# A change to a kernel

A Trainium2 kernel in raw Bass. Each change is traced through the code before it is run; then its result is given, and at the end why.

## The inputs

From the reference program:

~~~python
kernel_name = 'mk_xattn_ffn_d2_seqx_r4_9d0046'
~~~

The reference program's inputs, by name, type and shape:

~~~text
x: float32 [2, 512, 1024]
ctx_4096: float32 [2, 1024, 1024]
L0_xattn_wq: float32 [1024, 1024]
L0_xattn_wk: float32 [256, 1024]
L0_xattn_wv: float32 [256, 1024]
L0_xattn_wo: float32 [1024, 1024]
L0_xattn_ln_w: float32 [1024]
L0_ffn_W_base: float32 [1024, 1024]
L0_ffn_b_base: float32 [1024]
L0_ffn_W_router: float32 [8, 1024]
L0_ffn_A: float32 [8, 16, 1024]
L0_ffn_B: float32 [8, 1024, 16]
L1_xattn_Wq: float32 [1024, 4096]
L1_xattn_Wk: float32 [1024, 512]
L1_xattn_Wv: float32 [1024, 512]
L1_xattn_Wo: float32 [4096, 1024]
L1_ffn_A_w: float32 [512, 1024]
L1_ffn_B_w: float32 [1024, 512]
L1_ffn_Wq_w: float32 [16, 1024]
L1_ffn_keys: float32 [64, 16]
~~~

## The kernel

This version passes the check below. Parts that the changes do not touch are left out, as marked.

~~~python
from contextlib import ExitStack
import concourse.bass as bass
from concourse import mybir
F32 = mybir.dt.float32
F32R = mybir.dt.float32r
ALU = mybir.AluOpType
ACT = mybir.ActivationFunctionType
X = mybir.AxisListType.X
ds = bass.ds
P = 128
B, T, D = 2, 512, 1024
S = 1024
DC = D // P
TT = T // P
H0, KV0, HD0 = 32, 8, 32
R0 = H0 // KV0
# ... lines 17 to 19 left out
C0, C1 = S // P, S1 // P
# ... lines 21 to 35 left out
G_KV0, G_Q0, G_WO0, G_K1, G_A0, G_BASE, G_B0, G_V1 = 0, 8, 16, 24, 32, 33, 41, 42
# ... lines 37 to 41 left out
UT = C0 // 2
GT = R0 * UT
NT0 = KV0 * GT
VR, VW = 2 * HD0, 3 * HD0 + 1
NK0 = 3 * HD0
# ... lines 47 to 49 left out
NACC = 96
# ... lines 51 to 58 left out
NST = len(STAGE)
ST_K0, ST_K1, ST_V1, ST_KV1 = 0, 4, 12, 20
PT1 = 3
# ... lines 62 to 68 stand in the diff
    ctx = ExitStack()
    with ctx:
        def sb(name, shape, dt, stack=ctx):
            return stack.enter_context(nc.sbuf_tensor(name, shape, dt))
        def sem(name):
            return ctx.enter_context(nc.semaphore(name))
        k0s = nc.dram_tensor("k0s", [B, 2, KV0 * HD0, S], F32).ap()
        k1s = nc.dram_tensor("k1s", [B, 2, KV1, P, S1], F32).ap()
        sum0s = nc.dram_tensor("sum0s", [B, KV0, R0 * T], F32).ap()
        inv0s = nc.dram_tensor("inv0s", [B, KV0, R0 * T], F32).ap()
# ... lines 79 to 88 left out
        ah = sb("ah", [P, 2, T], F32R)
        al = sb("al", [P, 2, T], F32R)
        sgh, sgl = ah, al
        ident = sb("ident", [P, P], F32)
# ... lines 93 to 104 left out
        rs = sb("rs", [P, 2, TT, R0], F32)
        rinv = sb("rinv", [P, 2, TT, R0], F32)
        pv = sb("pv", [P, TT, 14], F32)
        m8 = sb("m8", [P, TT, 8], F32)
        rp = sb("rp", [P, TT, 8], F32)
# ... lines 110 to 124 stand in the diff
            v0h = sb("v0h", [P, C0, KV0 * HD0], F32R, part)
            v0l = sb("v0l", [P, C0, KV0 * HD0], F32R, part)
            with ExitStack() as inner:
                ch = sb("ch", [P, DC, S], F32R, inner)
                cl = sb("cl", [P, DC, S], F32R, inner)
                craw = sb("craw", [P, 2, S], F32, inner)
                stx = sb("stx", [P, 4, T], F32R, inner)
            with ExitStack() as inner:
                kp = sb("kp", [P, 3, S], F32R, inner)
                qp = sb("qp", [P, 2, R0, T], F32R, inner)
# ... lines 135 to 143 stand in the diff
            pl1 = sb("pl1", [P, PT1, T], F32R, part)
            k1h = sb("k1h", [P, S1], F32R, part)
            k1l = sb("k1l", [P, S1], F32R, part)
            v1h = sb("v1h", [P, C1, P], F32R, part)
            v1l = sb("v1l", [P, C1, P], F32R, part)
            q1h = sb("q1h", [P, 2, T], F32R, part)
            q1l = sb("q1l", [P, 2, T], F32R, part)
            rb1 = sb("rb1", [P, T], F32, part)
        with ExitStack() as part:
            bias_sb = sb("bias_sb", [P, D], F32, part)
            gwide0 = sb("gwide0", [P, TT, P], F32, part)
            logT = sb("logT", [P, T], F32, part)
        with ExitStack() as part:
# ... lines 157 to 163 left out
        ps = ctx.enter_context(nc.psum_tensor("ps", [P, 8, 512], F32))
# ... lines 165 to 168 left out
        SB0 = 0
        OB0 = (6, 7)
        st_bank = lambda u: 2 + 2 * (u % 2)
# ... lines 172 to 203 left out
        q_packed = [[sem(f"q_packed{i}{j}") for j in range(R0)] for i in range(2)]
        k_packed = [sem(f"k_packed{i}") for i in range(2)]
        kv_landed = sem("kv_landed")
        m_packed = [sem(f"m_packed{i}") for i in range(2)]
        vw_ready = sem("vw_ready")
        ones_laid = sem("ones_laid")
        s0_ready = sem("s0_ready")
# ... lines 211 to 221 stand in the diff
        sum0_stored = [sem(f"sum0_stored{i}") for i in range(2)]
        sum0_landed = sem("sum0_landed")
        inv0_done = sem("inv0_done")
# ... lines 225 to 244 left out
        dve_steps = sem("dve_steps")
# ... lines 246 to 254 left out
        def unit1(b, h, j):
            return b * NU + h * R1 + j
        def tile0(b, g, j, u):
# ... lines 258 to 267 stand in the diff
            return b * H1 + h * R1 + j
        ROUTER, ROUTED, LOW0, GATE0, ZB0, GATE1 = 0, 5, 6, 7, 1, (0, 5, 6, 7)
        NLN, NFP, NFA, NFD = 5, 6, 4, 11
# ... lines 271 to 302 left out
        def _(sp):
            def wait(semaphore, value):
                sp.wait_ge(semaphore, value)
                sp.sem_inc(sp_steps, 1)
# ... lines 307 to 313 left out
            with sp.Fori(0, B) as b:
                def load_g(w, src, cols=D, extra=0):
                    wait(g_lo, b * NG + extra + (w + 1))
                    sp.dma_start(graw[:, w % 2, 0:cols], src).then_inc(g_landed[w % 2], 16)
# ... lines 318 to 320 left out
                def rows(w, c, lo=0, n=D):
                    return w[c * P:(c + 1) * P, lo:lo + n]
# ... lines 323 to 330 left out
                for c in range(DC):
                    load_g(G_KV0 + c, rows(w_kv0, c, 0, 512), 512)
                    load_ctx(0, c)
                    if c == 1:
                        wait(out_stored, b * (TT * 16) + 16)
                        sp.dma_start(x[:, :, :], x_in[ds(b, 1)].rearrange("a (t p) d -> p (a t) d", p=P)).then_inc(x_landed, 16)
                def store(i, acc, dst_h, dst_l):
                    wait(acc_evac, b * NACC + (acc + 2))
                    high, low = stage(i)
                    sp.dma_start(dst_h, high.bitcast(F32)).then_inc(st_done[STAGE[i]], 16)
                    sp.dma_start(dst_l, low.bitcast(F32)).then_inc(st_done[STAGE[i]], 16)
                def wait_stores(first, last):
                    for slot in sorted(set(STAGE[first:last])):
                        wait(*stored(b, max(i for i in range(first, last) if STAGE[i] == slot)))
# ... lines 345 to 348 left out
                def v1_dst(part, c):
                    return v1s[ds(b, 1), part, c].rearrange("a p n -> p (a n)")
                load_g(G_Q0, wq0_tile(0))
                load_g(G_Q0 + 1, wq0_tile(1))
                for i in range(4):
                    store(ST_K0 + i, A_KV0 + i, k0_dst(0, i), k0_dst(1, i))
                load_g(G_Q0 + 2, wq0_tile(2))
                load_g(G_Q0 + 3, wq0_tile(3))
                def pack_k(g):
                    for r in range(3):
                        sp.dma_start(kp[r * HD0:(r + 1) * HD0, g % 3, :].bitcast(F32),
                                     k0s[ds(b, 1), r // 2, g * HD0:(g + 1) * HD0, :].rearrange("a p s -> p (a s)")).then_inc(k_packed[g % 2], 16)
                def pack_q(g, j):
                    for r in range(3):
# ... lines 363 to 372 stand in the diff
                def load_sums(g):
                    wait(sum0_stored[0], sum0_count(b, g, 2))
                    wait(sum0_stored[1], sum0_count(b, g, 3))
                    sp.dma_start(sum0[:, :], sum0s[ds(b, 1), g, :].rearrange("a (p n) -> (a p) n", p=P)).then_inc(sum0_landed, 16)
                def store_inverses(g):
                    wait(inv0_done, b * KV0 + g + 1)
                    sp.dma_start(inv0s[ds(b, 1), g, :].rearrange("a (p n) -> (a p) n", p=P), inv0[:, :]).then_inc(inv0_stored, 16)
                def load_inverses(g):
                    wait(inv0_stored, b * (KV0 * 16) + (g + 1) * 16)
                    if g > 0:
                        wait(act0_done, b * KV0 + g)
                    for j in range(R0):
                        sp.dma_start(rb0[j * HD0:(j + 1) * HD0, :],
                                     inv0s[ds(b, 1), g, j * T:(j + 1) * T].to_broadcast([HD0, T])).then_inc(rb0_landed, 16)
                wait_stores(ST_K0, ST_K1)
                wait(acc_evac, b * NACC + (A_KV0 + 9))
                pack_k(0)
                pack_k(1)
                wait(acc_evac, b * NACC + (A_Q0 + 2))
                for j in range(R0):
                    pack_q(0, j)
                load_g(G_Q0 + 4, wq0_tile(4))
                wait(acc_evac, b * NACC + (A_Q0 + 3))
                for j in range(R0):
                    pack_q(1, j)
                for g in range(5, KV0):
                    load_g(G_Q0 + g, wq0_tile(g))
                load_g(G_WO0, rows(wo0, 0))
# ... lines 401 to 436 stand in the diff
                for c in range(4, DC):
                    load_g(G_WO0 + c, rows(wo0, c))
                    load_ctx(1, c - 2)
                load_ctx(1, 6)
                load_g(G_K1, rows(w_kv1, 0, 0, 512), 512)
                load_ctx(1, 7)
                for c in range(1, DC):
                    load_g(G_K1 + c, rows(w_kv1, c, 0, 512), 512)
                load_g(G_A0, a0.rearrange("(c p) n -> p c n", p=P))
                load_g(G_BASE, rows(wbase, 0))
# ... lines 447 to 455 left out
                def load_k1(h, lo, hi):
                    for part, dst in ((0, k1h), (1, k1l)):
                        sp.dma_start(dst[:, lo:hi].bitcast(F32), k1s[ds(b, 1), part, ds(h, 1), :, lo:hi].rearrange("a h p s -> p (a h s)")).then_inc(kv_landed, 16)
                def load_v1(h, lo, hi):
                    for part, dst in ((0, v1h), (1, v1l)):
                        sp.dma_start(dst[:, lo:hi, :].bitcast(F32), v1s[ds(b, 1), part, lo:hi, :, ds(h * HD1, HD1)].rearrange("a c p n -> p (a c) n")).then_inc(kv_landed, 16)
# ... lines 462 to 482 left out
                def head_weights(h, more):
                    for j in range(1, R1):
                        load_q(head1(b, h, j), wq1_tile(h * R1 + j))
                    for c in range(DC):
                        if c == 4 and more:
                            load_q(head1(b, h + 1, 0), wq1_tile((h + 1) * R1))
                            wait(s_ready, tile1(b, h + 1, 0, 0))
                            load_k1(h + 1, 0, S)
                            load_k1(h + 1, S, S1)
                            wait(p_used, chunk1(b, h + 1, 0, 0) + NUSED)
# ... lines 493 to 498 left out
                for c in range(DC):
                    load_g(G_Z + c, rows(aw, c, 0, N1), N1)
                for c in range(ZB):
                    load_g(G_BW + c, rows(bw, c))
                for t in range(TT):
                    wait(acc_evac, b * NACC + (A_BW + 2 * t + 3))
                    sp.dma_start(out[ds(b, 1), t * P:(t + 1) * P].rearrange("a p d -> p (a d)"), x[:, t, :]).then_inc(out_stored, 16)
            sp.wait_ge(out_stored, B * (TT * 16) + 16)
        @block.tensor
        def _(pe):
            def mm3(o, wh, wl, mh, ml, start, stop, check=True):
                pe.matmul(o, wh, mh, start=start, stop=False, skip_group_check=not check)
                pe.matmul(o, wh, ml, start=False, stop=False, skip_group_check=not check)
                return pe.matmul(o, wl, mh, start=False, stop=stop, skip_group_check=not check)
# ... lines 513 to 519 stand in the diff
                    pe.wait_ge(acc_evac, b * NACC + (n + 1))
                def gemm(w0, extra, acc, chunks, before=None):
                    n = len(chunks)
                    for c in range(n):
                        s = (w0 + c) % 2
                        for wait in chunks[c][0]:
                            wait()
                        pe.wait_ge(g_lo, G(b, w0 + c) + extra)
                        first, last = c == 0, c == n - 1
                        for k in range(8):
                            if first and before is not None:
                                before(k)
                            for o, wh, wl, mh, ml, opens, check in chunks[c][1](c, s, k):
                                mm = mm3(o, wh, wl, mh, ml, first and opens, last, check)
                            if k == 7:
                                mm.then_inc(g_used, 1)
                            elif last:
                                mm.then_inc(acc_done, 1)
                def evacuated(n, extra=0):
                    def wait(k):
                        pe.wait_ge(acc_evac, b * NACC + extra + (n + k + 2))
                    return wait
# ... lines 542 to 553 left out
                def transpose_x(p, before=None):
                    for t in range(TT):
                        pe.wait_ge(xn_ready, b * (4 * TT) + (p * TT + t + 1))
                        for c in range(DC):
                            if t == 0 and before is not None:
                                before(c)
                            tr = pe.transpose(ps[:, c, t * P:(t + 1) * P], xn[:, t, c * P:(c + 1) * P], ident[:, :])
                            if t == TT - 1:
                                tr.then_inc(xt_ready, 1)
                def split_x(p):
                    def wait(c):
# ... lines 565 to 590 stand in the diff
                        if g == 0:
                            split_x(0)(c)
                        w = slice(c * P, (c + 1) * P)
# ... lines 594 to 603 stand in the diff
                        pe.wait_ge(qt_lo, head1(b, h, j) + 1)
                        if j >= 3:
                            pe.wait_ge(rb_done, unit1(b, h, j) - 1)
                    for c in cs:
                        mm = mm3(ps[:, q_bank(j), :], qwh[:, c, :], qwl[:, c, :], xh[:, c, :], xl[:, c, :], c == 0, c == DC - 1)
                    if cs[-1] == DC - 1:
                        mm.then_inc(qt_done, 1)
                def transpose_p(bank, e, c, exps):
                    if c == 0:
                        pe.wait_ge(e_done, exps)
                    for t in range(TT):
                        tr = pe.transpose(ps[:, bank, t * P:(t + 1) * P], e[:, t, c * P:(c + 1) * P], ident[:, :])
                    tr.then_inc(t_ready, 1)
                def broadcast_rinv(bank, src, ready, count, u):
                    pe.wait_ge(ready, count)
                    for t in range(TT):
                        tr = pe.transpose(ps[:, bank, t * P:(t + 1) * P], src(t), ident[:, :])
                    tr.then_inc(rb_ready, 1)
# ... lines 622 to 631 stand in the diff
                                       qp[0:NK0 + 2, g % 2, j, :], start=True, stop=True)
                    mm.then_inc(st_ready, 1)
                def pv0(g, j, u):
                    if u == 0:
# ... lines 636 to 666 stand in the diff
                    def bank(c, s, k):
                        w = slice((k // 2) * P, (k // 2 + 1) * P)
# ... lines 669 to 673 left out
                ring_bank = out_bank(lambda c: ah[:, c % 2, :], lambda c: al[:, c % 2, :])
                def output0_read(k):
                    if k in OB0:
                        pe.wait_ge(o0_free, head0(b, KV0 - 1, 2 + OB0.index(k)) + (H0 + 3))
                gemm(G_WO0, 0, A_WO0, [(split_act(X_WO0 + c), ring_bank) for c in range(DC)], output0_read)
# ... lines 679 to 684 left out
                def router(p):
                    for c in range(DC):
                        split_x(p)(c)
                        mm = mm3(ps[:, ROUTER, :], wrh[:, c, :], wrl[:, c, :], xh[:, c, :], xl[:, c, :], c == 0, c == DC - 1)
                    mm.then_inc(ff_pe, 1)
# ... lines 690 to 692 left out
                for c in range(DC):
                    mm = mm3(ps[:, LOW0, :], wa(gh, c), wa(gl, c), xh[:, c, :], xl[:, c, :], c == 0, c == DC - 1)
                    if c == 1:
                        pe.wait_ge(ff_dve, b * NFD + 1)
                        for t in range(TT):
                            tr = pe.transpose(ps[:, ROUTED, t * P:(t + 1) * P], logT[:, t * P:(t + 1) * P], ident[:, :])
                        tr.then_inc(ff_pe, 1)
                mm.then_inc(g_used, 1)
                def banks0_read(k):
# ... lines 702 to 705 left out
                    if k == GATE0:
                        pe.wait_ge(ff_dve, b * NFD + 3)
                        for t in range(TT):
                            tr = pe.transpose(ps[:, GATE0, t * P:(t + 1) * P], gwide0[:, t, :], ident[:, :])
# ... lines 710 to 726 left out
                with pe.Fori(0, KV1) as h:
                    def scores1(j, t):
# ... lines 729 to 733 left out
                        for k in range(3):
                            m = slice(k * 512, (k + 1) * 512)
                            mm = mm3(ps[:, s_bank(j, t) + k, :], q1h[:, j % 2, w], q1l[:, j % 2, w], k1h[:, m], k1l[:, m], True, True)
# ... lines 737 to 784 left out
                for c in range(DC):
                    s = (G_Z + c) % 2
                    pe.wait_ge(g_lo, G(b, G_Z + c))
                    for k in range(ZB):
                        w = slice(k * P, (k + 1) * P)
                        mm = mm3(ps[:, ZB0 + k, :], gh[:, s, w], gl[:, s, w], xh[:, c, :], xl[:, c, :], c == 0, c == DC - 1)
                    mm.then_inc(g_used, 1)
                    if c == 0:
                        pe.wait_ge(ff_dve, b * NFD + 5)
                        for t in range(TT):
                            mm = pe.matmul(ps[:, ROUTED, t * E1:(t + 1) * E1], q16T[:, t * P:(t + 1) * P], keys_sb[:, :], start=True, stop=True)
                        mm.then_inc(ff_pe, 1)
                    if c == 4:
                        pe.wait_ge(ff_dve, b * NFD + 7)
                        for k in range(ZB):
                            for t in range(TT):
                                tr = pe.transpose(ps[:, GATE1[k], t * P:(t + 1) * P], gwide1[:, t, k * P:(k + 1) * P], ident[:, :])
# ... lines 802 to 806 left out
        def _(sc):
            def hi(o, i, scale=1.0):
                return sc.activation(o, i, ACT.Copy, scale=scale)
# ... lines 810 to 816 left out
            with sc.Fori(0, B) as b:
                def g_split(w, extra=0, slots=0):
# ... lines 819 to 821 left out
                    hi(gh[:, w % 2, 0:n], graw[:, w % 2, 0:n]).then_inc(g_hi, 1)
                def q_split(u):
                    sc.wait_ge(q_landed, u * 16 + 16)
                    sc.wait_ge(qt_done, u + 1)
                    hi(qwh[:, :, :], qraw[:, :, :]).then_inc(q_hi, 1)
                def a_split(c, w, extra=0):
                    sc.wait_ge(g_used, G(b, w - 2) + extra)
                    hi(ah[:, c % 2, :], act[:, c, :]).then_inc(a_hi, 1)
                def evac(k, o, phase, w_last):
                    wait_bank(sc, b, phase, k, w_last)
                    hi(o, ps[:, k, :]).then_inc(ev_hi, 1)
                def xt_split(p):
                    for c in range(DC):
                        sc.wait_ge(xt_ready, b * (4 * DC) + (p * DC + c + 1))
                        hi(xh[:, c, :], ps[:, c, :], lnw_sb[:, c:c + 1] if p == 0 else 1.0).then_inc(xt_hi, 1)
                def ctx_split(pas, c):
                    sc.wait_ge(ctx_landed[c % 2], b * (2 * DC * 8) + (pas * DC // 2 + c // 2 + 1) * 16)
                    hi(ch[:, c, :], craw[:, c % 2, :]).then_inc(ctx_hi, 1)
# ... lines 840 to 843 left out
                for k in range(8):
                    evac(k, stage(ST_K0 + k)[0] if k < 4 else v0h[:, 2 * k - 8:2 * k - 6, :].rearrange("p a n -> p (a n)"), F_KV0, G_KV0 + 7)
                g_split(G_Q0 + 1)
# ... lines 847 to 853 stand in the diff
                    sc.wait_ge(g_used, G(b, G_Q0 + g))
                    hi(qh[:, g, :], ps[:, g, :], SCALE0).then_inc(ev_hi, 1)
                    g_split(G_Q0 + g + 2)
                    if g == 5:
                        split_max0(0)
                def q_evac(h, j, o, scale):
                    sc.wait_ge(qt_done, head1(b, h, j) + 2)
                    hi(o, ps[:, q_bank(j), :], scale).then_inc(qt_hi, 1)
                def exp0(g, j, u):
                    n = tile0(b, g, j, u)
# ... lines 864 to 878 stand in the diff
                    sc.wait_ge(t_ready, n + 1)
                    sc.wait_ge(p_used, n + (1 + NUSED - slots))
                    hi(o[:, slot, :], ps[:, bank, :]).then_inc(p_hi, 1)
                def copy_rb(u, o, bank):
                    sc.wait_ge(rb_ready, u + 1)
                    sc.wait_ge(act_done, u + 1)
# ... lines 885 to 897 stand in the diff
                low_out0(KV0 - 1, R0 - 1)
                for c in range(2, DC):
                    g_split(G_WO0 + c)
                    sc.wait_ge(act0_done, b * KV0 + c + 1)
                    a_split(c, G_WO0 + c)
# ... lines 903 to 915 left out
                sc.activation(ex0[:, :, :], comb[:, :, :], ACT.Exp).then_inc(ff_act, 1)
# ... lines 917 to 992 left out
        def _(po):
            po.sem_inc(g_lo, 2)
            po.sem_inc(q_lo, 1)
            po.sem_inc(lo0_pool, NACC)
            po.memset(neghalf[:, :], -0.5).then_inc(pool_c, 1)
            po.memset(ident[:, :], 0.0).then_inc(pool_c, 1)
            po.wait_ge(pool_c, 2)
            po.affine_select(out=ident[:, :], in_=ident[:, :], compare_op=ALU.not_equal, fill=1.0, base=0,
                             pattern=[[-1, P]], channel_multiplier=1).then_inc(const_ready, 1)
            with po.Fori(0, B) as b:
                def lo(o, i, h):
                    return po.tensor_tensor(o, i, h.bitcast(F32), ALU.subtract)
                def g_split(w, extra=0):
                    po.wait_ge(g_hi, b * NG + extra + (w + 1))
                    n = cols_of(w)
                    s = w % 2
                    lo(gl[:, s, 0:n], graw[:, s, 0:n], gh[:, s, 0:n]).then_inc(g_lo, 1)
                def q_split(u):
                    po.wait_ge(q_hi, u + 1)
                    lo(qwl[:, :, :], qraw[:, :, :], qwh[:, :, :]).then_inc(q_lo, 1)
                def inv_root(i):
                    po.wait_ge(ln_dve, b * NLN + (i + 1))
                    po.tensor_tensor(rstd[:, :], ve[:, :], neghalf[:, :], ALU.pow).then_inc(ln_pool, 1)
                def ctx_split(pas, c):
                    po.wait_ge(ctx_hi, b * (2 * DC) + (pas * DC + c + 1))
                    lo(cl[:, c, :], craw[:, c % 2, :], ch[:, c, :]).then_inc(ctx_lo, 1)
                for c in range(DC):
                    g_split(G_KV0 + c)
                    ctx_split(0, c)
                    if c in (3, 5):
# ... lines 1023 to 1033 stand in the diff
                po.sem_inc(pool_steps, 1)
                po.wait_ge(g_lo, G(b, G_Q0 + 3))
                po.sem_inc(pool_steps, 1)
                po.memset(kp[NK0:NK0 + 2, :, :].bitcast(F32), 1.0).then_inc(ones_laid, 1)
                po.wait_ge(ones_laid, b + 1)
# ... lines 1039 to 1051 stand in the diff
                for g in range(KV0):
                    for j in range(R0):
                        for u in range(UT - 1):
                            lo0(g, j, u)
# ... lines 1056 to 1060 left out
                for c in range(2, DC):
                    g_split(G_WO0 + c)
# ... lines 1063 to 1070 left out
                po.wait_ge(xn_ready, b * (4 * TT) + 2 * TT)
                po.wait_ge(bias_landed, b * 16 + 16)
                for t in range(TT):
                    add = po.tensor_tensor(x[:, t, :], x[:, t, :], bias_sb[:, :], ALU.add)
                add.then_inc(bias_added, 1)
# ... lines 1076 to 1089 left out
        @block.vector
        def _(v):
            v.sem_inc(p_lo, NPT)
# ... lines 1093 to 1100 stand in the diff
            for i in range(8 - TOP0):
                v.memset(pv[:, :, E0 + i:E0 + i + 1], -1.0 - i)
                pad = v.memset(rp[:, :, TOP0 + i:TOP0 + i + 1], -1.0 - i)
# ... lines 1104 to 1109 left out
            with v.Fori(0, B) as b:
                links = [0]
                def link(ins):
# ... lines 1113 to 1115 left out
                    v.sem_inc(dve_steps, 1)
                def lo(o, i, h):
                    return v.tensor_tensor(o, i, h.bitcast(F32), ALU.subtract)
# ... lines 1119 to 1154 left out
                def evac(k, i, o, h):
                    v.wait_ge(ev_hi, b * NEV + (i + 1))
                    lo(o, ps[:, k, :], h).then_inc(acc_evac, 1)
                def add_banks(phase, w_last, ph_extra=0, w_extra=0):
                    for k in range(8):
                        wait_bank(v, b, phase, k, w_last, ph_extra, w_extra)
                        xs = x[:, k // 2, (k % 2) * 512:(k % 2 + 1) * 512]
                        v.tensor_tensor(xs, ps[:, k, :], xs, ALU.add).then_inc(acc_evac, 1)
                def added(n):
                    v.wait_ge(acc_evac, b * NACC + (n + 1))
                def a_split(c, i, extra=0):
                    v.wait_ge(a_hi, b * NA + extra + (i + 1))
                    lo(al[:, c % 2, :], act[:, c, :], ah[:, c % 2, :]).then_inc(a_lo, 1)
                v.wait_ge(x_landed, b * 16 + 16)
                norm(0)
                for k in range(8):
                    if k < 4:
                        evac(k, k, *reversed(stage(ST_K0 + k)))
                    else:
# ... lines 1174 to 1195 stand in the diff
                def p_split(n, bank, o, h, slot):
                    v.wait_ge(p_hi, n + 1)
                    lo(o[:, slot, :], ps[:, bank, :], h[:, slot, :]).then_inc(p_lo, 1)
                def invert(u, o, i, exps):
                    v.wait_ge(e_done, exps)
                    v.reciprocal(o, i).then_inc(rinv_done, 1)
                def scale_out(u, o, rb, n):
# ... lines 1203 to 1212 stand in the diff
                                    ALU.add).then_inc(o0_free, 1)
                def invert0(g):
# ... lines 1215 to 1239 stand in the diff
                invert0(KV0 - 1)
                for c in range(2, DC):
                    a_split(c, X_WO0 + c)
                add_banks(F_WO0, G_WO0 + 7)
# ... lines 1244 to 1286 left out
                with v.Fori(0, KV1) as h:
                    def max1(j, t):
                        v.wait_ge(s_ready, tile1(b, h, j, t) + 1)
                        v.tensor_reduce(nmax[:, j % 2, t:t + 1], ps[:, s_bank(j, t):s_bank(j, t) + 3, :].rearrange("p a n -> p (a n)"), X, ALU.max,
                                        negate=True).then_inc(mx_done, 1)
# ... lines 1292 to 1390 left out
~~~

## The check

Each version is built for the chip and then run in the instruction-level simulator with its race detector on. The run must end, and the outputs must be finite and agree with the reference within bounds. A version can fail by a data race, a semaphore race, a deadlock, NaN or inf, wrong values, a read of memory that it has not written, or a refusal by the build. The simulator fills memory that was never written with NaN and refuses most reads of bytes that still belong to an earlier tile.

## Change 1, to the kernel above

~~~diff
--- before.py
+++ after.py
@@ -62,7 +62,9 @@
 NPT = 3
 NUSED = 4
 KVL = 8 * 16
-LAG0, LAG1 = 3, 2
+LAG0, LAG1 = 4, 2
+RP0, RE0 = 4, 2
+NI0 = 2 * GT + 1
 NDV = 34
 def block_program(nc, x_in, ctxT, w_kv0, w_kv1, wq0, wo0, lnw, wbase, bbase, a0, b0, wr0,
                   wq1, wo1, aw, bw, wr1, keysT, out):
@@ -110,15 +112,17 @@
         mr = sb("mr", [P, TT, 14], F32)
         ex0 = sb("ex0", [P, TT, E0], F32)
         comb = sb("comb", [P, TT, E0], F32)
+        half0 = sb("half0", [P, TT, R0, 2], F32)
         nm0 = sb("nm0", [P, TT, R0], F32)
         sum0 = sb("sum0", [P, R0 * T // P], F32)
         inv0 = sb("inv0", [P, R0 * T // P], F32)
         rb0 = sb("rb0", [P, T], F32)
+        nmh, nml = ah[0:R0, 0, :], al[0:R0, 0, :]
         low0 = qraw[:, :, :].rearrange("p (s a) n -> p s (a n)", s=2)
         t4 = sb("t4", [P, 4, TT], F32)
         with ExitStack() as part:
-            ph0 = sb("ph0", [P, UT, 2 * T], F32R, part)
-            pl0 = sb("pl0", [P, UT, 2 * T], F32R, part)
+            ph0 = sb("ph0", [P, RP0, 2 * T], F32R, part)
+            pl0 = sb("pl0", [P, RP0, 2 * T], F32R, part)
         xh = sb("xh", [P, DC, T], F32R)
         xl = sb("xl", [P, DC, T], F32R)
         with ExitStack() as part:
@@ -135,9 +139,9 @@
                 qh = sb("qh", [P, KV0, T], F32R, inner)
                 ql = sb("ql", [P, KV0, T], F32R, inner)
                 vw = sb("vw", [P, 2, C0, VW + 1], F32R, inner)
-                e0 = sb("e0", [P, UT - 1, 2 * T], F32, inner)
-                nmh = sb("nmh", [R0, T], F32R, inner)
-                nml = sb("nml", [R0, T], F32R, inner)
+                vx = sb("vx", [P, 2, 2, VW + 1], F32, inner)
+                e0 = sb("e0", [P, RE0, 2 * T], F32, inner)
+                ex = sb("ex", [P, 2, 2 * T], F32, inner)
         with ExitStack() as part:
             e1 = sb("e1", [P, 2 * TT, S1], F32, part)
             ph1 = sb("ph1", [P, PT1, T], F32R, part)
@@ -211,11 +215,10 @@
         mx0_done = sem("mx0_done")
         nm_turned = sem("nm_turned")
         nm_hi = sem("nm_hi")
-        nm_lo = sem("nm_lo")
+        nm_found = sem("nm_found")
         st_ready = sem("st_ready")
         exp0_done = sem("exp0_done")
         lo0_pool = sem("lo0_pool")
-        lo0_dve = sem("lo0_dve")
         pv0_done = sem("pv0_done")
         low0_out = sem("low0_out")
         o0_free = sem("o0_free")
@@ -258,10 +261,31 @@
             return b * NT0 + (g * GT + j * UT + u)
         def head0(b, g, j):
             return b * H0 + (g * R0 + j)
-        def pool0(b, g, j, u):
-            return b * (H0 * (UT - 1)) + ((g * R0 + j) * (UT - 1) + u)
-        def turned0(i):
-            return i + i // 3 if i < 12 else GT
+        def pool0(b, n):
+            return b * (H0 * (UT - 1)) + (NACC + n + 1)
+        def item0(b, g, k):
+            return b * (KV0 * NI0) + (g * NI0 + k)
+        def item_bank(g, k):
+            return SB0 + (g * NI0 + k) % 2
+        def split0(g, j, u):
+            return (g * R0 + j) * (UT - 1) + u
+        def ahead0(g, i):
+            if i < 10:
+                q, first, second, third = g + 1, [2 * i + 12], [2 * i + 13], []
+            elif i == 10:
+                return [], [(g + 1, 2 * GT)], [(g + 2, 0)] if g + 2 < KV0 else []
+            else:
+                q = g + 2
+                first, second, third = [([], [1], [2]), ([3], [4], [5]), ([6], [7], []), ([8], [9], []), ([10], [11], [])][i - 11]
+            return [[(q, k) for k in ks] if q < KV0 else [] for ks in (first, second, third)]
+        def early0(n):
+            if n < 2 * GT:
+                return [(0, n)]
+            if n == 2 * GT + 1:
+                return [(0, 2 * GT)]
+            if n == 2 * GT + 3:
+                return [(1, 0)]
+            return [(1, n - 2 * GT - 4)] if n > 2 * GT + 4 else []
         def sum0_count(b, g, j):
             return b * (H0 * 8) + (g * R0 + j) // 2 * 16 + 32
         def head1(b, h, j):
@@ -363,10 +387,9 @@
                         sp.dma_start(qp[r * HD0:(r + 1) * HD0, g % 2, j, :].bitcast(F32),
                                      (qh, ql)[r % 2][j * HD0:(j + 1) * HD0, g, :].bitcast(F32)).then_inc(q_packed[g % 2][j], 16)
                 def pack_max(g):
-                    wait(nm_lo, b * KV0 + g + 1)
-                    for j in range(R0):
-                        for r, row in ((0, nmh), (1, nml)):
-                            sp.dma_start(qp[NK0 + r:NK0 + r + 1, g % 2, j, :].bitcast(F32), row[j:j + 1, :].bitcast(F32)).then_inc(m_packed[g % 2], 16)
+                    wait(mx0_done, item0(b, g, 2 * GT) + (4 if g + 1 < KV0 else 3))
+                    for r, row in ((0, nmh), (1, nml)):
+                        sp.dma_start(qp[NK0 + r:NK0 + r + 1, g % 2, :, :].bitcast(F32), row.bitcast(F32)).then_inc(m_packed[g % 2], 16)
                 def store_sum(g, j):
                     wait(low0_out, head0(b, g, j) + 1)
                     sp.dma_start(sum0s[ds(b, 1), g, j * T:(j + 1) * T], low0[VW - 1:VW, j % 2, :]).then_inc(sum0_stored[j % 2], 16)
@@ -401,36 +424,42 @@
                 pack_max(0)
                 load_g(G_WO0 + 1, rows(wo0, 1))
                 wait(acc_evac, b * NACC + (A_Q0 + 9))
+                def next_q(g, j):
+                    if g + 2 < KV0:
+                        wait(st_ready, tile0(b, g, j, UT - 1) + 1)
+                        pack_q(g + 2, j)
                 for g in range(KV0):
                     more, later = g + 1 < KV0, g + 2 < KV0
+                    if g > 0:
+                        next_q(g - 1, 3)
                     if later:
                         if g > 0:
                             wait(st_ready, tile0(b, g, 0, 0))
                         pack_k(g + 2)
                     if g > 0:
+                        store_sum(g - 1, 2)
+                    next_q(g, 0)
+                    if g > 0:
                         store_sum(g - 1, 3)
                         load_sums(g - 1)
-                    for j in range(R0):
-                        if later:
-                            wait(st_ready, tile0(b, g, j, UT - 1) + 1)
-                            pack_q(g + 2, j)
-                        if j == 2 and g == KV0 - 1:
-                            load_g(G_WO0 + 2, rows(wo0, 2))
-                            load_g(G_WO0 + 3, rows(wo0, 3))
-                        if j == 1 and g > 0:
-                            store_inverses(g - 1)
-                            load_inverses(g - 1)
-                        if j == 2 and more:
-                            store_sum(g, 1)
-                            pack_max(g + 1)
-                            store_sum(g, 2)
-                        elif j in (0, 1, 2) and (j != 1 or not more):
-                            store_sum(g, j)
+                    next_q(g, 1)
+                    if g > 0:
+                        store_inverses(g - 1)
+                        load_inverses(g - 1)
+                    store_sum(g, 0)
+                    if more:
+                        pack_max(g + 1)
+                    else:
+                        load_g(G_WO0 + 2, rows(wo0, 2))
+                        load_g(G_WO0 + 3, rows(wo0, 3))
+                    next_q(g, 2)
+                    store_sum(g, 1)
+                store_sum(KV0 - 1, 2)
                 store_sum(KV0 - 1, 3)
                 load_sums(KV0 - 1)
                 store_inverses(KV0 - 1)
                 load_inverses(KV0 - 1)
-                wait(pv0_done, tile0(b, KV0 - 1, R0 - 1, UT - 1) + (1 + UT))
+                wait(pv0_done, tile0(b, KV0 - 1, R0 - 1, UT - 1) + 1)
                 load_ctx(1, 0)
                 load_ctx(1, 1)
                 sp.dma_start(bias_sb[:, :], bbase.rearrange("(a d) -> a d", a=1).to_broadcast([P, D])).then_inc(bias_landed, 16)
@@ -513,7 +542,6 @@
             pe.sem_inc(g_used, 2)
             pe.sem_inc(p_used, NUSED)
             pe.sem_inc(qt_done, 1)
-            pe.sem_inc(pv0_done, UT)
             pe.wait_ge(const_ready, 3)
             with pe.Fori(0, B) as b:
                 def wait_acc(n):
@@ -565,26 +593,29 @@
                         pe.wait_ge(xt_lo, b * (4 * DC) + (p * DC + c + 1))
                     return wait
                 transpose_x(0, evacuated(A_KV0))
-                def max_scores0(g, i):
-                    j, t = i // TT, i % TT
-                    if t == 0:
+                def max_scores0(g, k):
+                    j, t, half = k // (2 * TT), k // 2 % TT, k % 2
+                    if t == 0 and half == 0:
                         pe.wait_ge(q_packed[g % 2][j], b * (KV0 // 2 * 48) + (g // 2 + 1) * 48)
                         if j == 0:
                             pe.wait_ge(k_packed[g % 2], b * (KV0 // 2 * 48) + (g // 2 + 1) * 48)
                             if g == 0:
                                 wait_acc(A_Q0 + 2)
-                            else:
-                                pe.wait_ge(nm_lo, b * KV0 + g)
-                    pe.wait_ge(mx0_done, b * NT0 + (g * GT + i + 1))
-                    for half in range(2):
-                        mm = pe.matmul(ps[:, SB0 + half, :], qp[0:NK0, g % 2, j, t * P:(t + 1) * P],
-                                       kp[0:NK0, g % 3, half * 512:(half + 1) * 512], start=True, stop=True)
-                    mm.then_inc(s0_ready, 1)
+                    pe.wait_ge(mx0_done, item0(b, g, k) + (2 if k == 1 and g > 0 else 1))
+                    pe.matmul(ps[:, item_bank(g, k), :], qp[0:NK0, g % 2, j, t * P:(t + 1) * P],
+                              kp[0:NK0, g % 3, half * 512:(half + 1) * 512], start=True, stop=True).then_inc(s0_ready, 1)
                 def turn_max0(g):
-                    pe.wait_ge(mx0_done, b * NT0 + (g * GT + GT + 1))
+                    pe.wait_ge(mx0_done, item0(b, g, 2 * GT) + 1)
+                    pe.wait_ge(nm_found, b * KV0 + g + 1)
                     for t in range(TT):
-                        tr = pe.transpose(ps[0:R0, SB0, t * P:(t + 1) * P], nm0[:, t, :], ident[:, :])
+                        tr = pe.transpose(ps[0:R0, item_bank(g, 2 * GT), t * P:(t + 1) * P], nm0[:, t, :], ident[:, :])
                     tr.then_inc(nm_turned, 1)
+                def stream0(items):
+                    for g, k in items:
+                        if k < 2 * GT:
+                            max_scores0(g, k)
+                        else:
+                            turn_max0(g)
                 for g in range(KV0):
                     pe.wait_ge(g_lo, G(b, G_Q0 + g))
                     for c in range(DC):
@@ -594,10 +625,8 @@
                         mm = mm3(ps[:, g, :], gh[:, g % 2, w], gl[:, g % 2, w], xh[:, c, :], xl[:, c, :], c == 0, c == DC - 1)
                         if c == DC - 1:
                             mm.then_inc(g_used, 1)
-                        if 2 <= g < 6 and c % 2 == 1:
-                            max_scores0(0, (g - 2) * 4 + c // 2)
-                    if g == 5:
-                        turn_max0(0)
+                        if g >= 2:
+                            stream0(early0((g - 2) * DC + c))
                 def q_project(h, j, cs):
                     if cs[0] == 0:
                         pe.wait_ge(q_lo, head1(b, h, j) + 2)
@@ -622,10 +651,8 @@
                 def scores0(g, j, u):
                     n = tile0(b, g, j, u)
                     if j == 0 and u == 0:
-                        pe.wait_ge(m_packed[g % 2], b * (KV0 // 2 * 128) + (g // 2 + 1) * 128)
+                        pe.wait_ge(m_packed[g % 2], b * (KV0 // 2 * 32) + (g // 2 + 1) * 32)
                     pe.wait_ge(exp0_done, n + GT + 1)
-                    if u == 1:
-                        pe.wait_ge(lo0_dve, head0(b, g, j) + (H0 + 1))
                     for i in range(2):
                         c = 2 * u + i
                         mm = pe.matmul(ps[:, st_bank(u) + i, :], kp[0:NK0 + 2, g % 3, c * P:(c + 1) * P],
@@ -636,31 +663,32 @@
                         pe.wait_ge(o0_free, head0(b, g, j) + (H0 + 1))
                         if j == 0:
                             pe.wait_ge(vw_ready, b * KV0 + g + 1)
+                    o, n = ps[0:VW, OB0[j % 2], :], split0(g, j, u)
                     if u < UT - 1:
-                        pe.wait_ge(lo0_pool, pool0(b, g, j, u) + (NACC + 1))
+                        pe.wait_ge(lo0_pool, pool0(b, n))
                     else:
-                        pe.wait_ge(lo0_dve, head0(b, g, j) + (H0 + 2))
+                        pe.wait_ge(exp0_done, tile0(b, g, j, u) + (GT + 3))
                     for i in range(2):
                         c, m = 2 * u + i, slice(i * T, (i + 1) * T)
-                        pe.matmul(ps[0:VW, OB0[j % 2], :], vw[:, g % 2, c, 0:VW], ph0[:, u, m], start=c == 0, stop=False)
-                        mm = pe.matmul(ps[0:VW, OB0[j % 2], :], vw[:, g % 2, c, 0:VW], pl0[:, u, m], start=False, stop=c == C0 - 1)
+                        if u < UT - 1:
+                            pe.matmul(o, vw[:, g % 2, c, 0:VW], ph0[:, n % RP0, m], start=c == 0, stop=False)
+                            mm = pe.matmul(o, vw[:, g % 2, c, 0:VW], pl0[:, n % RP0, m], start=False, stop=False)
+                        else:
+                            mm = pe.matmul(o, vx[:, g % 2, i, 0:VW], ex[:, j % 2, m], start=False, stop=c == C0 - 1)
                     mm.then_inc(pv0_done, 1)
                 wait_acc(A_Q0 + 8)
                 pe.wait_ge(vw_ready, b * KV0 + 1)
                 pending = []
                 for g in range(KV0):
-                    more = g + 1 < KV0
                     for i in range(GT):
-                        if more and i < 12:
-                            max_scores0(g + 1, turned0(i))
+                        first, second, third = ahead0(g, i) if g + 1 < KV0 else ([], [], [])
+                        stream0(first)
                         scores0(g, i // UT, i % UT)
+                        stream0(second)
                         pending.append((g, i // UT, i % UT))
                         if len(pending) > LAG0:
                             pv0(*pending.pop(0))
-                        if more and i < 12 and i % 3 == 2:
-                            max_scores0(g + 1, turned0(i) + 1)
-                        if more and i == 12:
-                            turn_max0(g + 1)
+                        stream0(third)
                 for step in pending:
                     pv0(*step)
                 def out_bank(sh, sl):
@@ -847,7 +875,7 @@
                 xt_split(0)
                 def split_max0(g):
                     sc.wait_ge(nm_turned, b * KV0 + g + 1)
-                    hi(nmh[:, :], ps[0:R0, SB0, :]).then_inc(nm_hi, 1)
+                    hi(nmh, ps[0:R0, item_bank(g, 2 * GT), :]).then_inc(nm_hi, 1)
                 for i in range(ST_K0, ST_K1):
                     sc.wait_ge(*stored(b, i))
                 for g in range(KV0):
@@ -864,15 +892,21 @@
                     k = st_bank(u)
                     s = ps[:, k:k + 2, :].rearrange("p a n -> p (a n)")
                     sc.wait_ge(st_ready, n + 1)
-                    sc.wait_ge(pv0_done, n + 1)
                     if u < UT - 1:
-                        sc.activation(e0[:, u, :], s, ACT.Exp)
-                        sc.activation(ph0[:, u, :], s, ACT.Exp).then_inc(exp0_done, 1)
+                        m = split0(g, j, u)
+                        if m >= RE0:
+                            sc.wait_ge(lo0_pool, pool0(b, m - RE0))
+                        sc.activation(e0[:, m % RE0, :], s, ACT.Exp)
+                        if m >= RP0:
+                            last = m - RP0
+                            sc.wait_ge(pv0_done, b * NT0 + (last // (UT - 1) * UT + last % (UT - 1) + 1))
+                        sc.activation(ph0[:, m % RP0, :], s, ACT.Exp).then_inc(exp0_done, 1)
                     else:
-                        sc.activation(ph0[:, u, :], s, ACT.Exp)
-                        sc.activation(s, s, ACT.Exp).then_inc(exp0_done, 1)
+                        if g * R0 + j >= 2:
+                            sc.wait_ge(pv0_done, tile0(b, g, j, u) - 2 * UT + 1)
+                        sc.activation(ex[:, j % 2, :], s, ACT.Exp).then_inc(exp0_done, 1)
                 def low_out0(g, j):
-                    sc.wait_ge(pv0_done, tile0(b, g, j, UT - 1) + (1 + UT))
+                    sc.wait_ge(pv0_done, tile0(b, g, j, UT - 1) + 1)
                     sc.wait_ge(sum0_stored[j % 2], sum0_count(b, g, j) - 16)
                     sc.copy(low0[VR:VW, j % 2, :], ps[VR:VW, OB0[j % 2], :]).then_inc(low0_out, 1)
                 def p_split(n, bank, o, slot, slots):
@@ -885,13 +919,13 @@
                     sc.copy(o, ps[:, bank, :]).then_inc(rb_done, 1)
                 for g in range(KV0):
                     for i in range(GT):
+                        if i == 10 and g + 1 < KV0:
+                            split_max0(g + 1)
                         exp0(g, i // UT, i % UT)
                         if i == UT - 1 and g > 0:
                             low_out0(g - 1, R0 - 1)
                         elif i % UT == UT - 1 and i > UT:
                             low_out0(g, i // UT - 1)
-                        if i == 13 and g + 1 < KV0:
-                            split_max0(g + 1)
                 for t in range(2):
                     sc.wait_ge(act0_done, b * KV0 + t + 1)
                     a_split(t, G_WO0 + t)
@@ -1023,11 +1057,12 @@
                         inv_root((c - 3) // 2)
                 def lay_values(g):
                     if g > 1:
-                        po.wait_ge(pv0_done, tile0(b, g - 1, 0, 0) + UT)
+                        po.wait_ge(pv0_done, tile0(b, g - 1, 0, 0))
                         po.sem_inc(pool_steps, 1)
                     own = slice(g * HD0, (g + 1) * HD0)
                     po.tensor_copy(vw[:, g % 2, :, 0:HD0], v0h[:, :, own].bitcast(F32))
-                    po.tensor_copy(vw[:, g % 2, :, VR:VR + HD0], v0l[:, :, own].bitcast(F32)).then_inc(vw_ready, 1)
+                    po.tensor_copy(vw[:, g % 2, :, VR:VR + HD0], v0l[:, :, own].bitcast(F32))
+                    po.tensor_tensor(vx[:, g % 2, :, 0:HD0], v0h[:, C0 - 2:C0, own].bitcast(F32), v0l[:, C0 - 2:C0, own].bitcast(F32), ALU.add).then_inc(vw_ready, 1)
                 for w in range(G_Q0, G_Q0 + 4):
                     g_split(w)
                 po.wait_ge(ev_hi, b * NEV + (V_Q0 + 1))
@@ -1039,13 +1074,16 @@
                 po.sem_inc(pool_steps, 1)
                 po.memset(vw[:, :, :, HD0:VR].rearrange("p a c n -> p (a c) n").bitcast(F32), 0.0)
                 po.memset(vw[:, :, :, VW - 1:VW + 1].rearrange("p a c n -> p (a c) n").bitcast(F32), 1.0)
+                po.memset(vx[:, :, :, HD0:VW - 1].rearrange("p a c n -> p (a c) n"), 0.0)
+                po.memset(vx[:, :, :, VW - 1:VW + 1].rearrange("p a c n -> p (a c) n"), 1.0)
                 lay_values(0)
                 lay_values(1)
                 for w in range(G_Q0 + 4, G_WO0 + 2):
                     g_split(w)
                 def lo0(g, j, u):
+                    n = split0(g, j, u)
                     po.wait_ge(exp0_done, tile0(b, g, j, u) + (GT + 3))
-                    lo(pl0[:, u, :], e0[:, u, :], ph0[:, u, :]).then_inc(lo0_pool, 1)
+                    lo(pl0[:, n % RP0, :], e0[:, n % RE0, :], ph0[:, n % RP0, :]).then_inc(lo0_pool, 1)
                 def scale0(g):
                     po.wait_ge(rb0_landed, b * (KV0 * 64) + (g + 1) * 64)
                     po.tensor_tensor(act[:, g, :], act[:, g, :], rb0[:, :], ALU.mult).then_inc(act0_done, 1)
@@ -1093,8 +1131,7 @@
             v.sem_inc(acc_evac, 1)
             v.sem_inc(act_done, 1)
             v.sem_inc(qt_lo, 1)
-            v.sem_inc(mx0_done, 1)
-            v.sem_inc(lo0_dve, H0 + 1)
+            v.sem_inc(mx0_done, 2)
             v.sem_inc(o0_free, H0 + 2)
             v.memset(wrh[:, :, :].bitcast(F32), 0.0).then_inc(dve_c, 1)
             v.memset(wrl[:, :, :].bitcast(F32), 0.0).then_inc(dve_c, 1)
@@ -1174,22 +1211,33 @@
                         w = slice(2 * k - 8, 2 * k - 6)
                         evac(k, k, v0l[:, w, :].rearrange("p a n -> p (a n)"), v0h[:, w, :].rearrange("p a n -> p (a n)"))
                 xt_split(0)
-                def max0(g, i):
-                    j, t = i // TT, i % TT
-                    v.wait_ge(s0_ready, b * NT0 + (g * GT + i + 1))
-                    v.tensor_reduce(nm0[:, t, j:j + 1], ps[:, SB0:SB0 + 2, :].rearrange("p a n -> p (a n)"), X, ALU.max,
-                                    negate=True).then_inc(mx0_done, 1)
+                def max0(g, k):
+                    j, t, half = k // (2 * TT), k // 2 % TT, k % 2
+                    v.wait_ge(s0_ready, b * (2 * NT0) + (g * 2 * GT + k + 1))
+                    v.tensor_reduce(half0[:, t, j, half:half + 1], ps[:, item_bank(g, k), :], X, ALU.max).then_inc(mx0_done, 1)
+                def join_max0(g):
+                    v.wait_ge(mx0_done, item0(b, g, 2 * GT) + 2)
+                    v.sem_inc(dve_steps, 1)
+                    v.tensor_reduce(nm0[:, :, :], half0[:, :, :, :], X, ALU.max, negate=True).then_inc(nm_found, 1)
                 def split_max0(g):
                     v.wait_ge(nm_hi, b * KV0 + g + 1)
-                    lo(nml[:, :], ps[0:R0, SB0, :], nmh[:, :]).then_inc(nm_lo, 1)
+                    lo(nml, ps[0:R0, item_bank(g, 2 * GT), :], nmh).then_inc(mx0_done, 1)
+                def stream0(items):
+                    for g, k in items:
+                        if k < 2 * GT:
+                            if k == 1 and g > 0:
+                                split_max0(g - 1)
+                            max0(g, k)
+                        if k == 2 * GT - 1:
+                            join_max0(g)
+                        if k == 2 * GT and g == KV0 - 1:
+                            split_max0(g)
                 for g in range(KV0):
                     v.wait_ge(ev_hi, b * NEV + (V_Q0 + g + 1))
                     scaled_lo(ql[:, g, :], ps[:, g, :], SCALE0, qh[:, g, :]).then_inc(acc_evac, 1)
-                    if 1 <= g < 5:
-                        for i in range(4):
-                            max0(0, (g - 1) * 4 + i)
-                    if g == 5:
-                        split_max0(0)
+                    if 1 <= g < KV0 - 1:
+                        for c in range(DC):
+                            stream0(early0((g - 1) * DC + c))
                 def q_evac(i, j, o, scale, h):
                     v.wait_ge(qt_hi, i + 1)
                     scaled_lo(o, ps[:, q_bank(j), :], scale, h).then_inc(qt_lo, 1)
@@ -1203,10 +1251,6 @@
                     v.wait_ge(p_used, n + (1 + NUSED))
                     v.wait_ge(rb_done, u + 2)
                     v.tensor_tensor(o, ps[:, PVB, :], rb, ALU.mult).then_inc(act_done, 1)
-                def lo0(g, j):
-                    k = st_bank(UT - 1)
-                    v.wait_ge(exp0_done, tile0(b, g, j, UT - 1) + (GT + 3))
-                    lo(pl0[:, UT - 1, :], ps[:, k:k + 2, :].rearrange("p a n -> p (a n)"), ph0[:, UT - 1, :]).then_inc(lo0_dve, 1)
                 def fold0(g, j):
                     v.wait_ge(low0_out, head0(b, g, j) + 1)
                     v.tensor_tensor(act[j * HD0:(j + 1) * HD0, g, :], ps[0:HD0, OB0[j % 2], :], low0[VR:VR + HD0, j % 2, :],
@@ -1215,25 +1259,16 @@
                     v.wait_ge(sum0_landed, b * (KV0 * 16) + (g + 1) * 16)
                     v.reciprocal(inv0[:, :], sum0[:, :]).then_inc(inv0_done, 1)
                 for g in range(KV0):
-                    more = g + 1 < KV0
                     for i in range(GT):
-                        if more and i < 12:
-                            max0(g + 1, turned0(i))
-                        if i == 0 and g > 0:
-                            lo0(g - 1, R0 - 1)
-                        elif i % UT == 0 and i > 0:
-                            lo0(g, i // UT - 1)
-                        if more and i < 12 and i % 3 == 2:
-                            max0(g + 1, turned0(i) + 1)
+                        if g + 1 < KV0:
+                            for items in ahead0(g, i):
+                                stream0(items)
                         if i == UT - 1 and g > 0:
                             fold0(g - 1, R0 - 1)
                         elif i % UT == UT - 1 and i > UT:
                             fold0(g, i // UT - 1)
                         if i == 8 and g > 0:
                             invert0(g - 1)
-                        if more and i == 13:
-                            split_max0(g + 1)
-                lo0(KV0 - 1, R0 - 1)
                 for t in range(2):
                     a_split(t, X_WO0 + t)
                 fold0(KV0 - 1, R0 - 1)
~~~

### Trace

1. Hunks in order.
- LAG0 becomes 4; RP0=4, RE0=2 and NI0=33 appear.
- half0 is new; nmh/nml become views of ah/al; ph0/pl0 become rings of RP0.
- vx, ex and a smaller e0 replace the old e0 and the nm buffers.
- nm_lo and lo0_dve go; nm_found comes.
- The helpers item0, item_bank, split0, ahead0 and early0 come.
- pack_max becomes two DMAs, 32 counts in m_packed.
- The SP group loop is reordered; the pv0_done preload goes.
- PE: one max item per bank (0/1), and the last pv tile uses fp32 vx/ex.
- ACT: exp0 rings, split_max0 at i=10.
- Pool: vx laid, lo0 on rings.
- DVE: max0 per half, join_max0, a moved split_max0, lo0 removed.

2. Are all items produced once, in the same order on PE and DVE? With UT=4, GT=16, `early0` gives (0,0..31) for n=0..31, (0,32) at 33, (1,0) at 35 and (1,1..11) at 37..47. PE runs n=0..47 for g=2..7; DVE runs the same n for g=1..6. `ahead0(0,i)` gives 12..31 over i=0..9, the turn at 10 with (2,0), then 1..11 over i=11..15. The next group starts at 12. For g=6, q=8 is filtered out; for g=7 neither engine calls it. The streams match.

3. Does mx0_done free the right bank? It starts at 2. Item N reuses the bank of N-2. DVE increments through (g,31), then (g+1,0), then the split of (g,32), then (g+1,1). Item (1,0), N=33, waits 34 = 2+32, so (0,31) is read. Item (1,1), N=34, waits 34+2=36 = 2+32+1+1, which includes the split. Item (1,2) waits 36, also enough. The last turn, N=263, waits 264 = 2+262, so N=261 is read. Batch 1's item (0,0) waits 265 and (0,1) waits 266, everything of batch 0. All increments come from DVE, so no wait is met by a mixture.

4. Is join_max0 ordered? It waits `item0(b,g,2*GT) + 2`, 34 for g=0: 32 maxima. For g=1 it is 67 = 2+33+32, with the split counted. PE turns only after nm_found, and item (g+1,0) follows the turn on PE, so max0(g+1,0), which waits s0_ready, cannot overwrite half0 early. The next join likewise follows the transpose's read of nm0.

5. nmh/nml now lie in ah/al; is a stage store still reading them? The four K stores, for which ACT waits `stored(b, i)` before the Q loop, read craw and stx, not ah/al, and DVE writes nml after nm_hi. For later g, ACT writes nmh at i=10, after exp0(g,0), whose scores waited `m_packed`; so the pack DMA of g has landed. The a_split writes come after group 7's exps.

6. pack_max waits 36 for g=0, exactly after its split; for g=7 it waits 231+32+3=266. m_packed per batch is 4*32=128, matching PE's wait. The copy has destination `qp[NK0+r:NK0+r+1, g%2, :, :]`, [1,4,512], and source [4,512]. The element counts agree at 2048 and the order is row by row; the destination stays in one partition and the source's partitions are in dim 0. Whether the builder demands equal ranks is not printed and the Trainium skill does not say; this remains a residual risk.

7. Rings. e0 slot m%2: ACT waits `pool0(b, m - RE0)`, which is lo0 of m-2. ph0 slot m%4 waits pv0 of split m-4: m=4 (tile 5) waits count 1, tile 0; m=7 (tile 9) maps last=3 to tile 4, count 5. pl0 is written after exp0_done, hence after that wait. ex waits tile-8. Last m=95 waits last=91, tile 30*4+1=121, count 122. All correct.

8. st banks: the old DVE read of them is removed together with lo0_dve. scores0(n) waits n+17; lo0's unchanged wait n+19 for tile n implies a start of 18, so tile n-2's exp is finished and only ACT reads there.

9. Deadlock? PE iteration i issues scores0(i), needing exp(i-2), then pv(i-4). ACT's low_out0 at i=7 needs pv(3), issued at PE i=7. DVE's fold0 at i=7 follows items 26 and 27, which PE issues before pv(3). At i=10 PE issues scores0(10) (needs exp 8), then the turn (needs DVE's join at i=9); ACT waits for it before exp(10). At i=11 PE item (g+2,1) waits DVE's split, fed by ACT's i=10. No cycle arises. In the Q phase, ACT's split_max0(0) at g=5 needs PE gemm 6, c=1, whose weights ACT split at g=4; gemm 7's were split just before.

10. SP order: is each packing ahead of its reader? pack_q(g+2,0) follows tile (g,3), ahead of item (g+2,0) at i=10; j=1 precedes item 8 at i=14; j=2 follows pack_max, whose split is at i=11, ahead of item 16 in group g+1, i=2; j=3 opens SP's next group, ahead of item 24 at i=6. low_out0(g,2) needs store_sum(g,0), placed before pack_max; low_out0(g+1,0) needs store_sum(g,2), placed before next_q. These hold. invert0 at DVE i=8 needs store_sum(g-1,3), fed at ACT i=3. The lines that place scale0 and later lay_values are left out.

11. vx contents: columns 0:32 get v0h+v0l, 32:96 zero, 96:98 one; columns 0:97 are read, all written. The product gives the full value in rows 0:32, nothing in 64:96 and the sum in row 96, so fold0 still adds correctly. Both operands are fp32, the output is 512 columns in one bank, and `start` occurs only at c==0. lay_values for g>1 waits all pv of group g-2, with the preload consistently removed. Pool touches SBUF only.

12. Overlay and space: the second inner set is 12288+16384+16384+16384+6272+1568+8192+8192=85664 bytes, against 84096 before; half0 adds 128. Growth is small and the total cannot be formed. vx at 67712..69280 falls in craw slot 0, as part of vw already did; Pool writes after the Q evacuation wait. ex falls on stx, whose K stores ACT awaited. The context reload waits the final pv count, 128 per batch, covering e0, vx and ex.

13. Weighing: no race, hang or wrong count was found. The riskiest new access is DVE's late split of the turn bank against PE's item (g+1,1); `(2 if k == 1 and g > 0 else 1)` closes it. Remaining doubt lies in the rank of the packed DMA, the 1.7 KB of growth and the omitted Pool lines. The forecast is a pass.

Verdict before the run: it passes the check (chance of passing: 80 in 100).

### Result

The version passed the check. It also gave the right result on a Trainium2 chip.

## Why change 1 passed

A near version failed with a data race:

~~~text
PsumBankConflict: PSUM bank conflict (core 0): PE WRITE(ps) and the earlier Activation READ(ps) both use PSUM bank 0, partitions 0-31, and nothing orders them: the earlier instruction is Activation instruction #49 and engine PE is only synchronized with Activation instructions through #47.
Prior Instruction I-9532 : ACT Activation wait:S[nm_turned]>=R[Activation_tmp_9529] out=[dt.float32r@ah_set:[[1024, 4], [1, 512]]] in=[dt.float32@ps_set:[[4096, 4], [1, 512]], 0, 1, 0] func=ActivationFunctionType.Copy  update:S[nm_hi]++1
[cut]
~~~

From that version to this one:

~~~diff
--- before.py
+++ after.py
@@ -388,5 +388,5 @@
                                      (qh, ql)[r % 2][j * HD0:(j + 1) * HD0, g, :].bitcast(F32)).then_inc(q_packed[g % 2][j], 16)
                 def pack_max(g):
-                    wait(mx0_done, item0(b, g, 2 * GT) + 3)
+                    wait(mx0_done, item0(b, g, 2 * GT) + (4 if g + 1 < KV0 else 3))
                     for r, row in ((0, nmh), (1, nml)):
                         sp.dma_start(qp[NK0 + r:NK0 + r + 1, g % 2, :, :].bitcast(F32), row.bitcast(F32)).then_inc(m_packed[g % 2], 16)
@@ -602,5 +602,5 @@
                             if g == 0:
                                 wait_acc(A_Q0 + 2)
-                    pe.wait_ge(mx0_done, item0(b, g, k) + 1)
+                    pe.wait_ge(mx0_done, item0(b, g, k) + (2 if k == 1 and g > 0 else 1))
                     pe.matmul(ps[:, item_bank(g, k), :], qp[0:NK0, g % 2, j, t * P:(t + 1) * P],
                               kp[0:NK0, g % 3, half * 512:(half + 1) * 512], start=True, stop=True).then_inc(s0_ready, 1)
~~~

The easiest break is the turn bank. Item (0,32) and item (1,1) both use `SB0 + (g * NI0 + k) % 2`, which gives bank 0 for 32 and for 34. `turn_max0` writes it, ACT reads it for `nmh` and DVE reads it for `nml`; only then may PE write item (1,1).

`mx0_done` starts at 2. DVE adds 32 maxima, then the maximum of (1,0), then the split: 34, 35, 36. PE now waits `item0(b, g, k) + (2 if k == 1 and g > 0 else 1)`, which is 36 for (1,1). That covers DVE's split, which itself waited `nm_hi`, so ACT's read is covered too.

The near version waited 35, which the maximum of (1,0) already meets. Its message shows this: a PE write to bank 0 against the ACT Copy that waits `nm_turned` and updates `nm_hi`. Likely the PE instruction is item (1,1) or a later group's twin; the message prints no PE instruction.

Its `pack_max` wait of +3 was one short in the same way for every group but the last, so `nmh` and `nml` could be sent early; the message does not show that pair. The deciding rule is the message's: two engines' accesses to one bank must be ordered. The PSUM page agrees, by bank and 32-partition quadrant.

The trace in hindsight. The forecast was right. Step 3 decided it: (1,1) waits 36 = 2+32+1+1, which includes the split, and step 13 named this as the riskiest access. Step 6 closed the matching DMA wait, 36 for g=0 and 266 for g=7. 

The result settles step 6's doubt about a [1,4,512] destination with a [4,512] source: it builds and runs. It also settles the 1.7 KB of growth (1568+128 bytes) in step 12, whose overlay offsets assume stack placement.

Step 10 left the placing of scale0 and later lay_values open. Step 8 inferred the start of 18 for `exp0_done`, and step 5 relied on stage lines that are left out.

To carry over. When two engines read one PSUM bank before PE reuses it and one counter frees it, list the counter's increments in issue order and check that the wait reaches the last reader's, which may come after another bank's increment.
